# A change to a kernel

A Trainium2 kernel in raw Bass. Each change is traced through the code before it is run; then its result is given, and at the end why.

## The inputs

From the reference program:

~~~python
kernel_name = 'mk_flamingo_gated_d4_seqx_r8_c74a87'
~~~

The reference program's inputs, by name, type and shape:

~~~text
x: float32 [16, 128, 256]
ctx_2048: float32 [16, 128, 256]
mask_BxS2_bk0: bool [16, 128]
g_xattn: float32 [4]
g_ffn: float32 [4]
L0_xattn_decay: float32 []
L0_xattn_W_in: float32 [256, 256]
L0_xattn_b_in: float32 [256]
L0_xattn_W_out: float32 [256, 256]
L0_xattn_b_out: float32 [256]
L0_xattn_gamma: float32 [256]
L0_xattn_beta: float32 [256]
L0_ffn_weight: float32 [256, 256]
L0_ffn_scale_weight: float32 [256]
L0_ffn_bias: float32 [256]
L1_ffn_router_w: float32 [16, 256]
L1_ffn_w_gate: float32 [16, 256, 176]
L1_ffn_w_up: float32 [16, 256, 176]
L1_ffn_w_down: float32 [16, 176, 256]
L1_ffn_sh_gate: float32 [256, 704]
L1_ffn_sh_up: float32 [256, 704]
L1_ffn_sh_down: float32 [704, 256]
L1_ffn_sh_gate_w: float32 [256, 1]
L2_xattn_Wq: float32 [256, 256]
L2_xattn_Wk: float32 [256, 256]
L2_xattn_Wv: float32 [256, 256]
L2_ffn_wa: float32 [256, 16]
L2_ffn_rg: float32 [16, 256, 128]
L2_ffn_rgb: float32 [16, 128]
L2_ffn_rw1: float32 [16, 256, 128]
L2_ffn_rb1: float32 [16, 128]
L2_ffn_rw2: float32 [16, 128, 256]
L2_ffn_rb2: float32 [16, 256]
L2_ffn_sg: float32 [2, 256, 128]
L2_ffn_sgb: float32 [2, 128]
L2_ffn_sw1: float32 [2, 256, 128]
L2_ffn_sb1: float32 [2, 128]
L2_ffn_sw2: float32 [2, 128, 256]
L2_ffn_sb2: float32 [2, 256]
L3_xattn_gamma: float32 []
L3_ffn_gate_weight: float32 [16, 256]
L3_ffn_expert_bias: float32 [16]
L3_ffn_gate_proj: float32 [16, 128, 256]
L3_ffn_up_proj: float32 [16, 128, 256]
L3_ffn_down_proj: float32 [16, 256, 128]
L3_ffn_shared_gate: float32 [128, 256]
L3_ffn_shared_up: float32 [128, 256]
L3_ffn_shared_down: float32 [256, 128]
~~~

## The kernel

This version passes the check below. Parts that the changes do not touch are left out, as marked.

~~~python
import itertools
from contextlib import ExitStack
import concourse.bass as bass
from concourse import mybir
F32 = mybir.dt.float32
BF16 = mybir.dt.bfloat16
I32 = mybir.dt.int32
U8 = mybir.dt.uint8
ALU = mybir.AluOpType
ACT = mybir.ActivationFunctionType
AX = mybir.AxisListType
ds = bass.ds
P = 128
NB = 16
D = 256
C = D // P
NE = 16
W = D + 8
# ... lines 19 to 26 left out
PACKED = (("g_xattn", 4), ("g_ffn", 4), ("decay", 1), ("l0_bin", C), ("l0_gamma", D), ("l0_beta", D),
# ... lines 28 to 31 left out
class Chain:
    def __init__(self, eng, sem, base=0):
        self.eng, self.sem, self.base, self.n = eng, sem, base, 0
    def __call__(self, ins):
        ins.then_inc(self.sem, 1)
        self.n += 1
        self.eng.wait_ge(self.sem, self.base + self.n)
        return ins
def flat(ap):
    return ap.rearrange("p a b -> p (a b)")
class At:
    def __init__(self, k, j=None, steps=NB // 2 - 1):
        self.k, self.j, self.steps = k, j, steps
        self.u = k % 2
    def count(self, each, plus=0):
        if self.j is None:
            return self.k * each + plus
        return self.j * (2 * each) + (self.k * each + plus)
# ... lines 50 to 71 left out
def each_batch_far(eng, body):
    steps = NB // 2 - 2
# ... lines 74 to 83 left out
def _build(nc, io, top):
# ... lines 85 to 87 left out
    bank = [top.enter_context(nc.psum_tensor(f"bank{i}", [P, 512], F32)) for i in range(8)]
    x = sb("x", [P, NB, D])
    xn_wide = sb("xn_wide", [P, NB, W])
# ... lines 91 to 95 left out
    ones = sb("ones", [P, P])
    neg_half = sb("neg_half", [P, 64])
    stats = sb("stats", [P, NB, 6])
    var = sb("var", [P, 2, NB])
# ... lines 100 to 102 left out
    rstd = sb("rstd", [P, NB])
# ... lines 104 to 106 left out
    xs_wide = sb("xs_wide", [P, 2, W])
    xs = xs_wide[:, :, 0:D]
# ... lines 109 to 115 left out
    gbias = sb("gbias", [P, NE * 256], BF16)
# ... lines 117 to 130 left out
    slots_in, slots_out, bias_rows = io["slots_in"], io["slots_out"], io["bias_rows"]
    tg_x = sb("tg_x", [P, 4])
    tg_f = sb("tg_f", [P, 4])
    ZEROS = NE
    FIRST, LAST = 7, 12
    MIDDLE = 7
    ctxT_loaded, pack_loaded, late_loaded, rest_loaded = (
        top.enter_context(nc.semaphore(n)) for n in ("ctxT_loaded", "pack_loaded", "late_loaded", "rest_loaded"))
# ... lines 139 to 151 stand in the diff
        m = MOE[layer]
        n = m["E"] * C * 2 * m["I"]
        kp = m["I"] // m["parts"]
        gu = weights[:, 0:n].rearrange("p (e c i) -> p e c i", e=m["E"], c=C)
        routed_end = n + NE * m["parts"] * D
# ... lines 157 to 164 left out
    def kv_uses(home, end):
        return 16 * sum(kv_home[n] == home for n in range(end))
    def kv_place(home):
        return (row_space[:, 4 * D:6 * D], row_space[:, 6 * D:8 * D], flat(small["l0_win"]), flat(small["l0_wout"]),
                flat(small["l0_w"]))[home]
# ... lines 170 to 174 left out
    def kv_store(act, out, n):
# ... lines 176 to 181 left out
        act.dma_start(io["kv"][:, n, :], kv_place(home)).then_inc(kv_stored[home], 16)
    def load_experts(eng, layer):
        gu, dn, _, _, shared_dn = moe_views(layer)
        eng.dma_start(gu.rearrange("p e c i -> p (e c i)"), io[f"l{layer}_gu"]).then_inc(moe_loaded[layer - 1], 16)
        eng.dma_start(dn, io[f"l{layer}_dn"]).then_inc(moe_loaded[layer - 1], 16)
        eng.dma_start(shared_dn, io[f"l{layer}_sdn"]).then_inc(moe_loaded[layer - 1], 16)
    def carver(layer=None):
        names = [k for k, _ in PACKED]
        begin, end = (sum(n for _, n in PACKED[:names.index(k)]) for k in ("l0_gamma", "l1_router"))
        space, at, limit = (pack, [begin], end) if layer == 1 else (weights, [18 * (C * 2 * 128 + D)], WEIGHTS)
# ... lines 192 to 204 left out
    def pack_span(first, last):
        names = [k for k, _ in PACKED]
        begin, end = (sum(n for _, n in PACKED[:names.index(k) + i]) for i, k in enumerate((first, last)))
        return pack[:, begin:end]
    w_kv = pack_span("l2_wk", "l2_wv").rearrange("p (s c d) -> p s c d", s=2, c=C)
    def setup_and_decay(measure, root, stats_ready, rooted, zeroed):
        with ExitStack() as st:
            sem = lambda n: nc.alloc_semaphore(f"l0a_{n}")
            x_in = [sem(f"x_in{i}") for i in range(4)]
            ctx_in = [sem(f"ctx_in{i}") for i in range(4)]
            (cleared, gates_ready, own, cw_ready, based, beta_added, sums_done, sumT_ready, in_done, inT_ready,
             s_done, s_copied, spread, summed, g_ready, x_ready, w_ready, xs_cleared) = (
                sem(n) for n in ("cleared", "gates", "own", "cw", "based", "beta", "sums", "sumT", "in", "inT",
# ... lines 218 to 232 left out
            first = sum(n for _, n in PACKED[:[k for k, _ in PACKED].index("l0_scale")])
            quarter = lambda i: slice(4 * i, 4 * i + 4)
            w = small["l0_w"]
            block = st.enter_context(nc.Block())
            @block.sync
            def _(sp):
                for i in range(4):
                    sp.dma_start(x[:, quarter(i)], io["x"][:, quarter(i)]).then_inc(x_in[i], 16)
                for i in range(4):
                    sp.dma_start(ctx[:, quarter(i)], io["ctx"][:, quarter(i)]).then_inc(ctx_in[i], 16)
# ... lines 243 to 249 stand in the diff
                act.dma_start(pack[:, first:], io["pack"][:, first:]).then_inc(late_loaded, 16)
                act.dma_start(small["mask"][:], io["mask"]).then_inc(rest_loaded, 16)
                act.dma_start(small["l2_b2"][:], io["l2_b2"]).then_inc(rest_loaded, 16)
                act.wait_ge(pack_loaded, 16)
                nc.scalar.activation(K[:], small["decay"], ACT.Exp, scale=-1.0).then_inc(gates_ready, 1)
# ... lines 255 to 265 left out
            def _(pool):
                nc.gpsimd.memset(ident[:], 0.0).then_inc(cleared, 1)
                nc.gpsimd.memset(ones[:], 1.0).then_inc(cleared, 1)
                nc.gpsimd.memset(neg_half[:], -0.5).then_inc(cleared, 1)
                pool.iota(numbers_i[:], pattern=[[1, ROUTED]], base=0, channel_multiplier=0).then_inc(cleared, 1)
                pool.iota(lanes_i[:], pattern=[[0, 4]], base=1, channel_multiplier=1).then_inc(cleared, 1)
                pool.iota(base_i[:], pattern=[[NB * P, NE]], base=1, channel_multiplier=0).then_inc(cleared, 1)
                pool.iota(token_i[:], pattern=[[4 * P, NB], [1, 4]], base=-int(FAR), channel_multiplier=4
                          ).then_inc(cleared, 1)
                pool.iota(spare_i[:], pattern=[[P, 8]], base=4 * NB * P - int(FAR), channel_multiplier=1
                          ).then_inc(cleared, 1)
                pool.wait_ge(cleared, 8)
                nc.gpsimd.affine_select(out=ident[:], in_=ident[:], compare_op=ALU.not_equal, fill=1.0, base=0,
                                        pattern=[[-1, P]], channel_multiplier=1).then_inc(cleared, 1)
                nc.gpsimd.memset(xs_wide[:], 0.0).then_inc(xs_cleared, 1)
# ... lines 281 to 303 left out
            def _(dve):
# ... lines 305 to 315 left out
                dve.wait_ge(cleared, 9)
# ... lines 317 to 320 left out
                dve.sem_inc(cw_ready, 1)
# ... lines 322 to 366 left out
                for b in range(NB):
# ... lines 368 to 370 left out
                    nc.vector.scalar_tensor_tensor(x[:, b, :], xn[:, b, :], rstd[:, b:b + 1], x[:, b, :], ALU.mult,
# ... lines 372 to 376 left out
            def _(pe):
                pe.wait_ge(cw_ready, 1)
                nc.tensor.matmul(bank[0][:, 32:33], ones[:], cw[:, 0:1], start=True, stop=True)
# ... lines 380 to 397 left out
                nc.tensor.matmul(bank[1][0:NB, D:2 * D], ones[0:1, 0:NB], small["l0_bout"][0:1, :], start=False,
                                 stop=True).then_inc(s_done, 1)
                pe.wait_ge(s_copied, 1)
                for b in range(NB):
                    if b >= 4:
                        pe.wait_ge(summed, b - 3)
                    nc.tensor.matmul(bank[2 + b % 4][:, 0:D], ident[0:NB, b:b + 1].broadcast_to([NB, P]), summary,
# ... lines 405 to 411 left out
    def linear(measure, root, stats_ready, rooted, kept, blocked):
        with ExitStack() as st:
            sem = lambda n: nc.alloc_semaphore(f"l0f_{n}")
            normed, turned, xT_ready, y_ready, biased, added, own = (
                sem(n) for n in ("normed", "turned", "xT", "y", "biased", "added", "own"))
            block = st.enter_context(nc.Block())
# ... lines 418 to 424 stand in the diff
            def _(pool):
                for b in range(NB):
                    pool.wait_ge(normed, b + 1)
                    nc.gpsimd.tensor_tensor(x[:, b, :], x[:, b, :], small["l0_bias"], ALU.add).then_inc(biased, 1)
# ... lines 429 to 436 left out
            def _(pe):
                def turn(b):
                    pe.wait_ge(normed, b + 1)
                    if b >= 2:
                        pe.wait_ge(xT_ready, b - 1)
# ... lines 442 to 445 left out
                for b in range(NB):
                    if b + 1 < NB:
                        turn(b + 1)
                    pe.wait_ge(xT_ready, b + 1)
# ... lines 450 to 458 left out
            def _(act):
                def norm(b):
                    nc.scalar.activation(xn[:, b, :], x[:, b, :], ACT.Identity, bias=offset[:, b:b + 1],
                                         scale=rstd[:, b:b + 1]).then_inc(normed, 1)
                for b in range(3):
                    norm(b)
                for b in range(NB):
# ... lines 466 to 468 left out
                    nc.scalar.copy(flat(xT[:, b % 2]), XT[b % 2][:, 0:D]).then_inc(xT_ready, 1)
# ... lines 470 to 491 left out
    def masked_attention(measure, root, stats_ready, rooted, kept, blocked):
        carve = carver(1)
        with ExitStack() as st:
            sem = lambda n: nc.alloc_semaphore(f"l1a_{n}")
            (normed, turned, xT_ready, s_ready, m_ready, shift_ready, exp_ready, e_turned, eT_ready, y_ready, own,
# ... lines 497 to 504 left out
            bias_raw = carve([P, NE * 2])
            bias_part = [carve([P, NE]).bitcast(BF16) for _ in range(3)]
            b_in, b_parted, b_own, b_out, b_back = (sem(n) for n in ("b_in", "b_part", "b_own", "b_out", "b_back"))
            block = st.enter_context(nc.Block())
            XT, S, ET, Y = bank[0:2], bank[2:4], bank[4:6], bank[6:8]
            def there(b):
# ... lines 511 to 530 stand in the diff
                    if i < 2:
                        pool.wait_ge(b_parted, i + 1)
                        step(nc.gpsimd.tensor_tensor(bias_raw, bias_raw, bias_part[i], ALU.subtract))
                nc.gpsimd.memset(gbias[:], 0.0).then_inc(b_parted, 1)
                nc.gpsimd.memset(three_ones[:], 0.0).then_inc(b_parted, 1)
# ... lines 536 to 544 stand in the diff
                def turn(b):
                    pe.wait_ge(normed, b + 1)
                    if b >= 2:
                        pe.wait_ge(xT_ready, b - 1)
                    for c in range(C):
                        last = nc.tensor.transpose(XT[b % 2][:, c * P:(c + 1) * P], xn[:, b, c * P:(c + 1) * P], ident[:])
                    last.then_inc(turned, 1)
                def scores(b):
                    pe.wait_ge(xT_ready, b + 1)
# ... lines 554 to 583 left out
            def _(act):
                def norm(b):
                    nc.scalar.activation(xn[:, b, :], x[:, b, :], ACT.Identity, bias=offset[:, b:b + 1],
                                         scale=rstd[:, b:b + 1]).then_inc(normed, 1)
                def copy_x(b):
# ... lines 589 to 591 left out
                    nc.scalar.copy(flat(xT[:, b % 2]), XT[b % 2][:, 0:D]).then_inc(xT_ready, 1)
# ... lines 593 to 658 left out
    def many_heads(tiles, scattered):
        H, HD, G, W, N = 32, 8, 4, 32, 8
        ROOT_SCALE = 8192.0
        carve = carver()
        with ExitStack() as st:
# ... lines 664 to 674 stand in the diff
            of_token = slots_out[0:NB * P * 4].rearrange("(t p i) d -> p t i d", p=P, i=4)
            sq = flat(small["l0_win"])
            qk = small["l0_wout"]
            pvT = flat(small["l0_w"])
            mean = [carve([P, 2 * H]) for _ in range(2)]
# ... lines 680 to 684 left out
            v = [carve([P, C, G * 4, W]) for _ in range(2)]
# ... lines 686 to 695 left out
            per_token = lambda a: a.rearrange("p (t e) -> p t e", t=NB)
            rt = dict(rep=per_token(spare[:, 0:NB * PAD]), row=spare[:, NB * PAD:(PAD + 2) * NB].rearrange(
                "p (i t) -> p i t", i=2), prob=per_token(spare2[:, 0:NB * PAD]), before=spare2[:, NB * PAD:NB * PAD + P],
                sel=carve([P, NB, NE]), acc=carve([P, NE * MIDDLE]), go_on=carve([P, NE * MIDDLE]), tiles=tiles,
                lg=second_logits)
# ... lines 701 to 707 stand in the diff
            place = lambda c: slice(2 * HD * c, 2 * HD * c + HD)
            iterations = range(-6, NB + 3)
            def there(b):
                return 0 <= b < NB
            @block.sync
            def _(sp):
                for b in range(NB):
                    if b >= 2:
                        sp.wait_ge(row_added, 4 * (b - 1))
                    sp.dma_start(rows[:, b % 2], of_token[:, b]).then_inc(ready[b % 2], 16)
                    for n in ((), (0, 1), ())[b] if b < 3 else (b - 1,):
                        if n < KV_HEADS.start:
                            sp.dma_start(kv[:, n], io["kv"][:, n, :].rearrange("p (s d) -> p s d", s=2)
                                         ).then_inc(kv_in[n % 4], 16)
                gu, dn, _, _, shared_dn = moe_views(2)
                gu, each = flat(gu.rearrange("p e c i -> p e (c i)")), C * 2 * MOE[2]["I"]
                sp.dma_start(gu[:, NB * each:], io["l2_gu"][:, NB * each:]).then_inc(moe_loaded[1], 16)
                sp.dma_start(shared_dn, io["l2_sdn"]).then_inc(moe_loaded[1], 16)
                sp.dma_start(dn, io["l2_dn"]).then_inc(moe_loaded[1], 16)
                for t0, t1 in ((0, 12), (12, NB)):
                    sp.wait_ge(scaled, 2 * t1)
                    sp.wait_ge(v_ready, C * t1)
                    sp.dma_start(gu[:, t0 * each:t1 * each], io["l2_gu"][:, t0 * each:t1 * each]
                                 ).then_inc(moe_loaded[1], 16)
            @block.gpsimd
            def _(pool):
                nc.gpsimd.memset(rowmask[:], 1.0).then_inc(mask_ready, 1)
                for i in range(2):
                    nc.gpsimd.memset(v[i][:], 0.0).then_inc(mask_ready, 1)
                pool.wait_ge(mask_ready, 3)
                for i in range(2):
                    for c in range(C):
                        nc.gpsimd.memset(v[i][:, c, :, 2 * HD * c + HD], 1.0).then_inc(mask_ready, 1)
                pool.wait_ge(mask_ready, 7)
                for g in range(G):
                    rm = rowmask[32 * g:32 * g + 32]
                    nc.gpsimd.affine_select(out=rm, in_=rm, compare_op=ALU.is_ge, fill=0.0, base=0,
                                            pattern=[[-HD, 4]], channel_multiplier=1).then_inc(mask_ready, 1)
                pool.wait_ge(mask_ready, 11)
                for g in range(G):
                    rm = rowmask[32 * g:32 * g + 32]
                    nc.gpsimd.affine_select(out=rm, in_=rm, compare_op=ALU.is_ge, fill=0.0, base=HD - 1,
                                            pattern=[[HD, 4]], channel_multiplier=-1).then_inc(mask_ready, 1)
                pool.wait_ge(mask_ready, 15)
                make_before(pool, rt, tri_ready)
                step = Chain(pool, pool_own)
                def scatter(t, i):
                    if (t, i) == (0, 0):
                        pool.wait_ge(placed, 2)
                    pool.indirect_dma_start(out=slots_in, in_=xn_wide[:, t, :], in_offset=None,
# ... lines 758 to 760 left out
                def rstds(b):
                    pool.wait_ge(var_ready, b + 5)
                    nc.gpsimd.tensor_tensor(rr[:, b % 2, :], vv[:, b % 2, :], neg_half[:, 0:2],
                                            ALU.pow).then_inc(rstd_ready, 1)
# ... lines 765 to 788 left out
            def _(pe):
                def small_results_taken(b):
                    if there(b - 3):
                        pe.wait_ge(l_ready, b - 2)
                    else:
                        pe.wait_ge(xT_ready, b + 4)
                    if b == count_in:
                        pe.wait_ge(cnt_copied, 1)
# ... lines 797 to 812 left out
                def values(b, c):
# ... lines 814 to 818 left out
                    for g in range(G):
                        for j in range(4):
                            last = nc.tensor.matmul(PV[W * j:W * j + W, g * P:(g + 1) * P],
                                                    v[b % 2][:, c, 4 * g + j, :], e[:, G * c + g, j, :],
                                                    start=(c == 0 and g == 0), stop=(c == C - 1),
                                                    skip_group_check=True, tile_position=(0, W * j))
                    last.then_inc(pv_done, 1)
                def turn_qk(b):
# ... lines 827 to 829 left out
                    else:
                        pe.wait_ge(xT_ready, 2)
# ... lines 832 to 841 left out
                def turn_x(b):
# ... lines 843 to 846 left out
                    elif b == -2:
                        pe.wait_ge(xT_ready, 1)
# ... lines 849 to 851 left out
                            last = nc.tensor.transpose(T[:, c * P:(c + 1) * P], xs[:, (b + 3) % 2, c * P:(c + 1) * P],
                                                       ident[:])
                    if there(b - 3):
                        pe.wait_ge(r_normed, b - 2)
                        for c in range(C):
# ... lines 857 to 872 stand in the diff
                    last.then_inc(lg_ready, 1)
                def project(b):
                    pe.wait_ge(xT_ready, b + 1)
                    if b >= 2:
# ... lines 877 to 880 left out
                for b in iterations:
# ... lines 882 to 889 left out
                    if there(b):
                        scores(b, 1)
                    if there(b + 3) or there(b - 3):
                        turn_x(b)
# ... lines 894 to 902 stand in the diff
                    act.wait_ge(s_ready, N * b + G * c + g + 1)
                    if g == 0 and b:
                        act.wait_ge(pv_done, C * (b - 1) + c + 1)
                    nc.scalar.activation(e[:, G * c + g].rearrange("p j q -> p (j q)"), S[g][:], ACT.Exp,
# ... lines 907 to 912 left out
                def copy_x(b):
# ... lines 914 to 919 left out
                    nc.scalar.copy(xxT[:, half].rearrange("p i q -> p (i q)"),
                                   T[:, half.start * D:half.stop * D]).then_inc(xT_ready, 1)
                def copy_v(b):
# ... lines 923 to 929 left out
                    if there(b - 3):
                        act.wait_ge(lg_ready, b - 2)
                        nc.scalar.activation(second_logits[:, b - 3, :], T[:, D:D + NE], ACT.Exp, scale=-1.0
                                             ).then_inc(l_ready, 1)
# ... lines 934 to 941 left out
                for n in KV_HEADS:
                    act.wait_ge(kv_done, n + 1)
                    nc.scalar.copy(flat(kv[:, n]), S[n % 4][:]).then_inc(kv_copied, 1)
                act.wait_ge(mask_ready, 7)
                act.wait_ge(kv_copied, NB)
                for b in iterations:
# ... lines 948 to 958 stand in the diff
            @block.vector
            def _(dve):
                nc.vector.memset(mv[:], 1.0).then_inc(cleared, 1)
                nc.vector.memset(rt["prob"], FILL).then_inc(cleared, 1)
                nc.vector.memset(best[:], FILL).then_inc(cleared, 1)
                dve.wait_ge(cleared, 3)
                dve.wait_ge(mask_ready, 15)
                def add_row(b, i):
                    if i == 0:
                        dve.wait_ge(ready[b % 2], 16 * (b // 2 + 1))
                    else:
                        dve.wait_ge(row_added, 4 * b + i)
                    nc.vector.scalar_tensor_tensor(x[:, b, :], rows[:, b % 2, i, :], weight[:, b, i:i + 1],
                                                   x[:, b, :], ALU.mult, ALU.add).then_inc(row_added, 1)
                means = itertools.count(1)
                def moments(sides, at):
                    for _, b in sides:
                        nc.vector.bn_stats(stats[:, b, :], x[:, b, :]).then_inc(mean_ready, 1)
                    for side, b in sides:
                        dve.wait_ge(mean_ready, next(means))
                        nc.vector.bn_aggr(mv[:, at % 2, side, :], stats[:, b, :]).then_inc(mean_ready, 1)
                    dve.wait_ge(mean_ready, [next(means) for _ in sides][-1])
                    nc.vector.tensor_scalar(vv[:, at % 2, :], mv[:, at % 2, :, 1], LN_EPS, None, ALU.add
                                            ).then_inc(var_ready, 1)
# ... lines 983 to 987 left out
                def route_norm(b):
                    nc.vector.tensor_scalar(xn[:, b, :], x[:, b, :], mv[:, b % 2, 1, 0:1], rr[:, b % 2, 1:2],
                                            ALU.subtract, ALU.mult).then_inc(r_normed, 1)
                def squares_sum(b):
# ... lines 992 to 994 left out
                    nc.vector.tensor_reduce(mean[b % 2][:], sq.rearrange("p (h d) -> p h d", d=HD), AX.X,
                                            ALU.add).then_inc(own, 1)
                def mean_of_squares(b):
                    m = mean[b % 2]
                    dve.wait_ge(own, b + 1)
                    nc.vector.tensor_scalar(m[:], m[:], 1.0 / HD, 1e-6, ALU.mult, ALU.add).then_inc(sum_ready, 1)
                def scale(b, i):
# ... lines 1002 to 1006 left out
                    nc.vector.tensor_tensor(qk[:, i].rearrange("p (h d) -> p h d", h=H),
                                            raw.rearrange("p (h d) -> p h d", d=HD),
                                            rn[b % 2][:, i * H:(i + 1) * H].unsqueeze(2).broadcast_to([P, H, HD]),
                                            ALU.mult).then_inc(scaled, 1)
                def spread(b):
# ... lines 1012 to 1014 left out
                    nc.vector.tensor_tensor(qm[b % 2][:],
                                            T[:, 0:D].rearrange("p (c q) -> p c q", c=C).unsqueeze(2)
                                            .broadcast_to([P, C, 4, P]),
                                            rowmask[:].unsqueeze(1).unsqueeze(3).broadcast_to([P, C, 4, P]),
                                            ALU.mult).then_inc(q_spread, 1)
                    nc.vector.tensor_copy(flat(kT[b % 2]), T[:, D:2 * D]).then_inc(k_ready, 1)
# ... lines 1021 to 1024 left out
                def divide(b):
                    dve.wait_ge(i_ready, b + 1)
                    nc.vector.tensor_tensor(o[:].rearrange("p (c k) d -> p k c d", c=C),
                                            each[:, :, 0:HD].rearrange("p (k c) d -> p k c d", c=C),
                                            inv[:].rearrange("p (k c) -> p k c", c=C).unsqueeze(3)
                                            .broadcast_to([P, 4 * G, C, HD]), ALU.mult).then_inc(o_ready, 1)
                def finish(b):
                    dve.wait_ge(o_ready, b + 1)
                    nc.vector.scalar_tensor_tensor(x[:, b, :], flat(o), tg_x[:, 2:3], x[:, b, :], ALU.mult,
                                                   ALU.add).then_inc(added, 1)
                route_step = Chain(dve, route_own)
                def choosing():
                    dve.wait_ge(l_ready, MIDDLE)
# ... lines 1038 to 1055 stand in the diff
                    if there(b + 4):
                        norm(b + 4)
                    if there(b - 2):
# ... lines 1059 to 1065 stand in the diff
                        scale(b + 1, 0)
                    if there(b + 2):
# ... lines 1068 to 1086 stand in the diff
                        add_row(b + 5, 2)
                    if there(b - 1):
                        divide(b - 1)
                    if there(b + 5):
# ... lines 1091 to 1097 stand in the diff
                    if there(b + 5):
                        dve.wait_ge(row_added, 4 * (b + 6))
                        sides.append((0, b + 5))
                    if there(b - 1):
                        dve.wait_ge(added, b)
# ... lines 1103 to 1108 stand in the diff
        carve = carver()
        with ExitStack() as st:
            sem = lambda n: nc.alloc_semaphore(f"l3a_{n}")
            (factors, normed, k_ready, v_ready, s_ready, m_ready, m_turned, xm_ready, st_ready, e_ready, pv_done,
             pv_copied, o_turned, i_ready, o_ready, back, added, mask_ready, cleared, own, measured, var_ready,
             rooted, r_normed, r_turned, rx_ready, l_ready, l_taken, tri_ready, marked, sel_ready, counted, cnt_copied,
             route_own, placed, pool_own, padded, c_turned, c_copied, bias_ready, b_added, joined, scaled, summed, head_var, late_own,
             late_rooted) = (
                sem(n) for n in ("f", "normed", "k", "v", "s", "m", "mt", "xm", "st", "e", "pv", "pvc", "ot", "i", "o",
                                 "back", "added", "mk", "clr", "own", "meas", "rvar", "rooted", "rnormed", "rturned",
                                 "rx", "l", "ltaken", "tri", "marked", "sel", "counted", "cntc", "rown", "placed",
# ... lines 1120 to 1140 left out
            count_in = (11, 15)
            scatter_in = {12: 4, 13: 6, 14: 6, 15: 20}
# ... lines 1143 to 1149 left out
            block = st.enter_context(nc.Block(no_gpsimd_drain=True))
# ... lines 1151 to 1168 left out
            def scores_at(t):
                first = t + AHEAD
# ... lines 1171 to 1177 left out
            def steps():
                for t in range(-AHEAD, N * (NB + 2) + 2):
                    yield t, t // N, t % N
            def there(b):
                return 0 <= b < NB
# ... lines 1183 to 1190 left out
            def _(pool):
# ... lines 1192 to 1214 left out
                nc.gpsimd.memset(half[:], 1.0).then_inc(mask_ready, 1)
                nc.gpsimd.memset(minus[:], 0.0).then_inc(mask_ready, 1)
                for i in range(2):
                    nc.gpsimd.memset(v[i][:], 1.0).then_inc(mask_ready, 1)
                pool.wait_ge(mask_ready, 4)
                for g in range(G):
                    rows = slice(32 * g, 32 * g + 32)
                    nc.gpsimd.affine_select(out=half[rows], in_=half[rows], compare_op=ALU.is_ge, fill=0.0, base=0,
                                            pattern=[[-HD, 2]], channel_multiplier=1).then_inc(mask_ready, 1)
                    nc.gpsimd.affine_select(out=minus[rows], in_=minus[rows], compare_op=ALU.not_equal, fill=-1.0,
                                            base=-HD, pattern=[[HD, 2]], channel_multiplier=1).then_inc(mask_ready, 1)
                pool.wait_ge(mask_ready, 4 + 2 * G)
                for g in range(G):
                    rows = slice(32 * g, 32 * g + 32)
                    nc.gpsimd.affine_select(out=half[rows], in_=half[rows], compare_op=ALU.is_ge, fill=0.0,
                                            base=HD - 1, pattern=[[HD, 2]], channel_multiplier=-1
                                            ).then_inc(mask_ready, 1)
                pool.wait_ge(mask_ready, 4 + 3 * G)
# ... lines 1233 to 1254 left out
                def roots(r):
                    pool.wait_ge(var_ready, r + 1)
                    if r >= 2:
                        pool.wait_ge(r_normed, r - 1)
# ... lines 1259 to 1261 left out
                def scatter(t, i):
                    if i == 0 and t in (0, FIRST):
                        pool.wait_ge(placed, 2 if t == 0 else 4)
# ... lines 1265 to 1290 left out
            def _(pe):
                def logits_taken(b):
                    if there(b - 3):
                        pe.wait_ge(l_taken, b - 2)
                    if b in count_in:
                        pe.wait_ge(cnt_copied, count_in.index(b) + 1)
                def turn_routed(r):
                    pe.wait_ge(r_normed, r + 1)
# ... lines 1299 to 1301 left out
                def logits(r):
# ... lines 1303 to 1306 left out
                    last.then_inc(l_ready, 1)
                def count(g):
                    chosen = rt["sel"][:, slice(*groups[g])]
                    n = NE * (groups[g][1] - groups[g][0])
                    pe.wait_ge(tri_ready, 2)
                    pe.wait_ge(sel_ready, g + 1)
                    nc.tensor.matmul(T[:, L + NE:L + NE + n], rt["before"][:], flat(chosen), start=True, stop=True)
                    nc.tensor.matmul(T[:, L + NE + n:L + NE + 2 * n].rearrange("p (e t) -> p e t", e=NE), ones[:],
                                     chosen.rearrange("p t e -> p e t"), start=True, stop=True).then_inc(counted, 1)
# ... lines 1316 to 1717 left out
    def place_tokens(layer, dve, step, rt, t0, t1, counted, PRE, CNT, placed):
# ... lines 1719 to 1726 left out
        dve.wait_ge(*counted)
# ... lines 1728 to 1741 left out
        nc.vector.tensor_scalar(row_in[:, sl, 0:k], best[:, sl, 0:k], -1.0, None, ALU.add).then_inc(placed, 1)
        nc.vector.tensor_scalar(xn_wide[:, sl, D:D + 4], best[:, sl, 0:4], TAG * layer, None, ALU.add).then_inc(placed, 1)
        yield
    def rank_experts(layer, dve, step, rt):
        routed = shape_of(layer)[1]
        count, cum, spare = (rt["tiles"][:, i, :] for i in range(3))
# ... lines 1748 to 1792 left out
    def make_before(pool, rt, tri_ready):
        nc.gpsimd.memset(rt["before"][:], 1.0).then_inc(tri_ready, 1)
        pool.wait_ge(tri_ready, 1)
        nc.gpsimd.affine_select(out=rt["before"][:], in_=rt["before"][:], compare_op=ALU.is_gt, fill=0.0, base=0,
                                pattern=[[1, P]], channel_multiplier=-1).then_inc(tri_ready, 1)
    def mixture(layer, rt, carve, t0, scattered, late=0):
        m = MOE[layer]
        I, parts = m["I"], m["parts"]
# ... lines 1801 to 1808 left out
        with ExitStack() as st:
            sem = lambda n: nc.alloc_semaphore(f"m{layer}_{n}")
# ... lines 1811 to 1818 left out
            route_own, sel_ready, counted, tri_ready, placed, tiles_listed = (
                sem(n) for n in ("r_own", "sel", "counted", "tri", "placed", "tiles"))
            normed, f_turned, f_xT, l_ready, taken, to_act, act_done, marked = (
# ... lines 1822 to 1832 left out
            block = st.enter_context(nc.Block(no_gpsimd_drain=True))
# ... lines 1834 to 1861 left out
            class Tile:
# ... lines 1863 to 1866 left out
                def there(self):
                    return self.j is not None or 0 <= self.c < total
                def count(self, plus=1):
                    return self.c + plus if self.j is None else self.j * U + (self.c + plus)
# ... lines 1871 to 1880 left out
            def each_step(eng, step):
                for c in range(U):
                    step(Tile(c))
                with eng.Fori(0, turns) as j:
# ... lines 1885 to 1889 left out
            def _(pool):
                if layer < 3:
                    make_before(pool, rt, tri_ready)
# ... lines 1893 to 1895 left out
                if layer == 1:
                    pool.wait_ge(zeroed, 16 * ZEROS)
                for t in range(t0 - late // k, NB):
                    if t in [g[0] for g in groups]:
                        pool.wait_ge(placed, 2 * [g[0] for g in groups].index(t) + 2)
                    for i in range(k):
                        if layer < 3 and i % 2 == 0:
                            pool.wait_ge(sh_gated, send_from + ((t - t0) * k + i) // 2)
                        pool.indirect_dma_start(out=slots_in, in_=xn_wide[:, t, :], in_offset=None,
                                                out_offset=bass.IndirectOffsetOnAxis(ap=row_in[:, t, i:i + 1], axis=0)
                                                ).then_inc(scattered, 16)
                for n in range(total):
                    pool.wait_ge(y_copied, n + 3)
                    pool.wait_ge(places, n + 1)
                    pool.indirect_dma_start(out=slots_out, in_=y[:, n % U, :], in_offset=None,
                                            out_offset=bass.IndirectOffsetOnAxis(ap=y_rows[:, n % U:n % U + 1], axis=0)
# ... lines 1912 to 1919 stand in the diff
                    sp.reg_load(held, n.of(tile_block))
                    at = sp.snap(held, min_val=0, max_val=NE * NB - 1)
                    if n.j is not None:
                        sp.wait_ge(turned, n.count(1 - U))
                        sp.wait_ge(picked, n.count(1 - U))
# ... lines 1925 to 1933 left out
            def _(pe):
# ... lines 1935 to 1944 left out
                def logits(b):
# ... lines 1946 to 1951 left out
                    last.then_inc(l_ready, 1)
# ... lines 1953 to 2013 left out
                def count(g):
                    if layer < 3:
                        pe.wait_ge(tri_ready, 2)
                    pe.wait_ge(sel_ready, g + 1)
                    if g:
                        pe.wait_ge(placed, 2 * g)
                    chosen = rt["sel"][:, slice(*groups[g])]
                    nc.tensor.matmul(PRE[g].rearrange("p t e -> p (t e)"), rt["before"][:], flat(chosen), start=True,
                                     stop=True)
                    nc.tensor.matmul(CNT[g], ones[:], chosen.rearrange("p t e -> p e t"), start=True,
                                     stop=True).then_inc(counted, 1)
                turn_pair(0)
                for n in range(len(chunks) + 2):
# ... lines 2027 to 2044 left out
                    if n == list_at:
                        pe.wait_ge(ranked, 1)
                        nc.tensor.matmul(LIST, ones[0:NE, :], ranks_of(rt)[2], start=True, stop=True).then_inc(listed, 1)
# ... lines 2048 to 2064 left out
                def gate_up(n, e):
                    out = GU[n.c % 2][:, 0:2 * I]
                    pe.wait_ge(xT_ready, n.count())
# ... lines 2068 to 2073 left out
                def turn_h(n):
                    pe.wait_ge(h_ready, n.count())
# ... lines 2076 to 2079 left out
                def down(n, e):
                    pe.wait_ge(hT_ready, n.count())
                    pe.wait_ge(y_copied, n.count())
# ... lines 2083 to 2099 left out
            def _(act):
                lg = rt["lg"]
                def front_copy(b):
                    act.wait_ge(f_turned, b + 1)
                    if b >= 2:
                        act.wait_ge(l_ready, b - 1 if b < ahead else b)
                    nc.scalar.copy(flat(front_x(b)), front_T(b)[:, 0:D]).then_inc(f_xT, 1)
# ... lines 2107 to 2113 left out
                if not fronted:
                    act.wait_ge(l_ready, ahead)
                    for home in (0, 1):
                        act.wait_ge(kv_stored[home], kv_uses(home, KV_ATTENTION.stop))
                def copy_pair(p):
# ... lines 2119 to 2121 left out
                    nc.scalar.copy(flat(sh_x[p % sh_sets]), s_XT[:]).then_inc(sh_xT, 1)
# ... lines 2123 to 2168 left out
            def _(dve):
# ... lines 2170 to 2233 left out
                choice, placement = ([part(g) for g in range(len(groups))] for part in (choosing, placing))
# ... lines 2235 to 2285 left out
                def hidden(n):
                    dve.wait_ge(sg_ready, n.count())
                    nc.vector.tensor_tensor(h[:, n.c % 2, :], h[:, n.c % 2, :], GU[n.c % 2][:, I:2 * I],
                                            ALU.mult).then_inc(h_ready, 1)
                def copy_y(n):
                    dve.wait_ge(y_ready, n.count())
# ... lines 2292 to 2299 left out
                def add_up(n):
                    dve.wait_ge(picked, n.count())
                    nc.vector.tensor_reduce(place[:, n.c % 4:n.c % 4 + 1], found[:, n.c % 2, :], AX.X,
                                            ALU.add).then_inc(totalled, 1)
                def put(n):
                    u = n.c % U
                    dve.wait_ge(totalled, n.count())
# ... lines 2307 to 2315 left out
    def combine_last():
        n = 4
        with ExitStack() as st:
            sem = lambda n: nc.alloc_semaphore(f"c3_{n}")
# ... lines 2320 to 2330 left out
            def _(act):
                for t in range(0, NB, 2):
                    act.wait_ge(added, place(t + 1, n - 1))
                    act.dma_start(io["out"][:, t:t + 2, :], x[:, t:t + 2, :]).then_inc(out_stored, 16)
# ... lines 2335 to 2361 left out
    def front():
        with nc.cleanup_on_exit():
# ... lines 2364 to 2367 left out
            def measure(dve, i):
# ... lines 2369 to 2371 left out
                nc.vector.tensor_tensor(var[:, 0, s], stats[:, s, 1], stats[:, s, 4], ALU.subtract).then_inc(mean_own, 1)
                nc.vector.tensor_tensor(var[:, 1, s], stats[:, s, 2], stats[:, s, 5], ALU.add).then_inc(mean_own, 1)
                dve.wait_ge(mean_own, 6 * i + 3)
                nc.vector.tensor_tensor(var[:, 0, s], var[:, 0, s], var[:, 0, s], ALU.mult).then_inc(mean_own, 1)
                nc.vector.tensor_scalar(var[:, 1, s], var[:, 1, s], 1.0 / D, LN_EPS, ALU.mult, ALU.add).then_inc(mean_own, 1)
# ... lines 2377 to 2380 left out
            def root(pool, i):
                s = half(i)
                pool.wait_ge(measured, i + 1)
                nc.gpsimd.tensor_tensor(rstd[:, s], var[:, 1, s], neg_half[:, 0:8], ALU.pow).then_inc(rooted, 1)
                pool.wait_ge(rooted, 2 * i + 1)
                nc.gpsimd.tensor_tensor(offset[:, s], nmean[:, s], rstd[:, s], ALU.mult).then_inc(rooted, 1)
# ... lines 2387 to 2392 left out
def kernel(**inputs):
# ... lines 2394 to 2415 left out
    arrays = {
        "x": i["x"].transpose(1, 0, 2), "ctx": i["ctx_2048"].transpose(1, 0, 2),
        "ctxT": i["ctx_2048"].reshape(NB, P, C, P).transpose(3, 0, 2, 1),
        "mask": np.broadcast_to(i["mask_BxS2_bk0"][None], (P, NB, P)),
# ... lines 2420 to 2431 left out
        "l2_gub": np.concatenate([i["L2_ffn_rgb"], i["L2_ffn_rb1"]], axis=1).reshape(P, NE * 2),
# ... lines 2433 to 2446 left out
    io, sent = {}, {}
    for name, a in arrays.items():
        a = np.ascontiguousarray(a)
        sent[f"in_{name}"] = a
        io[name] = nc.dram_tensor(f"in_{name}", a.shape, mybir.dt.from_np(a.dtype), kind="ExternalInput").ap()
# ... lines 2452 to 2457 stand in the diff
    got = run(nc, [sent], core_ids=[0]).results[0]["out_x"]
    return got.transpose(1, 0, 2)
~~~

## The check

Each version is built for the chip and then run in the instruction-level simulator with its race detector on. The run must end, and the outputs must be finite and agree with the reference within bounds. A version can fail by a data race, a semaphore race, a deadlock, NaN or inf, wrong values, a read of memory that it has not written, or a refusal by the build. The simulator fills memory that was never written with NaN and refuses most reads of bytes that still belong to an earlier tile.

## Change 1, to the kernel above

~~~diff
--- before.py
+++ after.py
@@ -139,13 +139,14 @@
     moe_loaded = [top.enter_context(nc.semaphore(f"moe_loaded{i}")) for i in range(3)]
     out_stored = top.enter_context(nc.semaphore("out_stored"))
     zeroed = top.enter_context(nc.semaphore("zeroed"))
+    strip_ready = top.enter_context(nc.semaphore("strip_ready"))
     kv_done, kv_copied = (top.enter_context(nc.semaphore(n)) for n in ("kv_done", "kv_copied"))
     kv_stored = [top.enter_context(nc.semaphore(f"kv_stored{i}")) for i in range(5)]
-    def write_zeros(eng, first, end):
-        of_block = slots_in.rearrange("(t p) d -> p t d", p=P)
-        for e in range(first, end):
-            eng.dma_start(of_block[:, e * NB:(e + 1) * NB, :], xs_wide[:, 0:1, :].broadcast_to([P, NB, W])
-                          ).then_inc(zeroed, 16)
+    def write_zeros(eng):
+        of_block = slots_in.rearrange("(b p t) d -> b p (t d)", p=P, t=NB)
+        strip = io["zeros"].rearrange("(a n) -> a n", a=1).broadcast_to([P, NB * W])
+        for e in range(NE):
+            eng.dma_start(of_block[e], strip).then_inc(zeroed, 16)
     MOE = {1: dict(E=20, I=176, parts=2, k=4, E_I=704), 2: dict(E=18, I=128, parts=1, k=2, E_I=256),
            3: dict(E=17, I=128, parts=1, k=4, E_I=128)}
     def moe_views(layer):
@@ -243,7 +244,8 @@
                 sp.dma_start(ctxT[:], io["ctxT"]).then_inc(ctxT_loaded, 16)
                 load_experts(sp, 1)
                 sp.wait_ge(xs_cleared, 1)
-                write_zeros(sp, 0, 2)
+                sp.dma_start(io["zeros"].rearrange("(a n) -> a n", a=NB // 2), flat(xs_wide[0:NB // 2])
+                             ).then_inc(strip_ready, 16)
             @block.scalar
             def _(act):
                 act.dma_start(pack[:, 0:first], io["pack"][:, 0:first]).then_inc(pack_loaded, 16)
@@ -418,7 +420,8 @@
             XT, Y = bank[0:2], bank[2:6]
             @block.sync
             def _(sp):
-                write_zeros(sp, 2, 7)
+                sp.wait_ge(strip_ready, 16)
+                write_zeros(sp)
                 for home in (2, 3):
                     sp.wait_ge(kv_stored[home], kv_uses(home, KV_SETUP.stop))
             @block.gpsimd
@@ -511,20 +514,12 @@
                 return 0 <= b < NB
             @block.sync
             def _(sp):
-                sp.dma_start(bias_raw, io["l2_gub"]).then_inc(b_in, 16)
-                for i in range(3):
-                    sp.wait_ge(b_parted, i + 1)
-                    sp.dma_start(bias_rows[i].rearrange("(p j) -> p j", j=NE * 2), bias_part[i]).then_inc(b_out, 16)
-                sp.wait_ge(b_out, 48)
-                sp.wait_ge(b_parted, 7)
-                sp.dma_start(gbias[0:3], bias_rows).then_inc(b_back, 16)
-                write_zeros(sp, 7, 10)
-                sp.wait_ge(b_back, 16)
                 for home in (3, 4):
                     sp.wait_ge(kv_stored[home], kv_uses(home, KV_LINEAR.stop))
             @block.gpsimd
             def _(pool):
                 step = Chain(pool, b_own)
+                pool.dma_start(bias_raw, io["l2_gub"]).then_inc(b_in, 16)
                 pool.wait_ge(b_in, 16)
                 for i in range(3):
                     nc.gpsimd.tensor_copy(bias_part[i], bias_raw).then_inc(b_parted, 1)
@@ -536,9 +531,13 @@
                 pool.wait_ge(b_parted, 5)
                 nc.gpsimd.memset(three_ones[0:3], 1.0).then_inc(b_parted, 1)
                 pool.wait_ge(b_parted, 6)
-                pool.sem_inc(b_parted, 1)
+                for i in range(3):
+                    pool.dma_start(bias_rows[i].rearrange("(p j) -> p j", j=NE * 2), bias_part[i]).then_inc(b_out, 16)
+                pool.wait_ge(b_out, 48)
+                pool.dma_start(gbias[0:3], bias_rows).then_inc(b_back, 16)
                 root(pool, 8)
                 root(pool, 9)
+                pool.wait_ge(b_back, 16)
             @block.tensor
             def _(pe):
                 pe.wait_ge(ctxT_loaded, 16)
@@ -664,11 +663,11 @@
             sem = lambda n: nc.alloc_semaphore(f"l2a_{n}")
             (normed, turned, xT_ready, p_ready, squared, sum_ready, root_ready, scaled, qk_turned, q_spread, k_ready,
              lg_ready, v_ready, s_ready, e_ready, pv_done, pvT_ready, turned_back, i_ready, o_ready, added, own,
-             pool_own, tri_ready, sel_ready, cnt_copied, placed, route_own, mask_ready, row_added, var_ready, rstd_ready, mean_ready, l_ready, r_normed, cleared) = (
+             pool_own, tri_ready, sel_ready, cnt_copied, placed, route_own, mask_ready, row_added, var_ready, rstd_ready, mean_ready, l_ready, r_normed, cleared, counted) = (
                 sem(n) for n in ("normed", "turned", "xT", "p", "sq", "sum", "root", "scaled", "qkt", "q", "k", "lg",
                                  "v", "s", "e", "pv", "pvT", "back", "i", "o", "added", "own", "pown", "tri", "sel",
                                  "cntc", "placed", "rown", "mk", "rowadd",
-                                 "var", "rstd", "mean", "lready", "rnormed", "clr"))
+                                 "var", "rstd", "mean", "lready", "rnormed", "clr", "counted"))
             ready = [sem(f"ready{u}") for u in range(2)]
             kv_in = [sem(f"kv_in{i}") for i in range(4)]
             kv = weights[:, 0:NB * 2 * D].rearrange("p (t s d) -> p t s d", t=NB, s=2)
@@ -701,7 +700,7 @@
             n_counts = NE * MIDDLE
             counts = spare[:, 0:2 * n_counts]
             count_in = MIDDLE + 4
-            scatter_in = {count_in + 2: 2, count_in + 3: 4, count_in + 4: 4, count_in + 5: 4}
+            scatter_in = {count_in + 3: 4, count_in + 4: 4, count_in + 5: 4, count_in + 6: 2}
             assert sum(scatter_in.values()) == 2 * MIDDLE
             block = st.enter_context(nc.Block(no_gpsimd_drain=True))
             S, PV, PROJ, T = bank[0:4], bank[4], bank[5:7], bank[7]
@@ -857,16 +856,19 @@
                             last = nc.tensor.transpose(T[:, D + c * P:D + (c + 1) * P],
                                                        xn[:, b - 3, c * P:(c + 1) * P], ident[:])
                     last.then_inc(turned, 1)
-                def count_and_route(b):
-                    pe.wait_ge(xT_ready, b + 4)
+                def count(b):
                     if b == count_in:
+                        pe.wait_ge(l_ready, b - 2)
                         chosen = rt["sel"][:, 0:MIDDLE]
                         pe.wait_ge(tri_ready, 2)
                         pe.wait_ge(sel_ready, 1)
                         nc.tensor.matmul(T[:, D + NE:D + NE + n_counts], rt["before"], flat(chosen), start=True,
                                          stop=True)
                         nc.tensor.matmul(T[:, D + NE + n_counts:D + NE + 2 * n_counts].rearrange(
-                            "p (e t) -> p e t", e=NE), ones[:], chosen.rearrange("p t e -> p e t"), start=True, stop=True)
+                            "p (e t) -> p e t", e=NE), ones[:], chosen.rearrange("p t e -> p e t"), start=True, stop=True
+                            ).then_inc(counted, 1)
+                def route_logits(b):
+                    pe.wait_ge(xT_ready, b + 4)
                     for c in range(C):
                         last = nc.tensor.matmul(T[:, D:D + NE], xT[:, 1, c, :], router[:, c, :], start=(c == 0),
                                                 stop=(c == C - 1))
@@ -894,9 +896,10 @@
                     if there(b):
                         values(b, 0)
                     if there(b - 3):
-                        count_and_route(b)
+                        route_logits(b)
                     if there(b + 3):
                         project(b + 3)
+                    count(b)
             @block.scalar
             def _(act):
                 def exps(b, c, g):
@@ -948,11 +951,11 @@
                     for n in range(N):
                         if there(b):
                             exps(b, *divmod(n, G))
-                        if n == 0 and there(b - 1):
+                        if n == 2 and there(b - 1):
                             copy_sums(b - 1)
-                        if n == 4 and (there(b + 3) or there(b - 3)):
+                        if n == 6 and (there(b + 3) or there(b - 3)):
                             copy_x(b)
-                        if n == 6 and (there(b + 1) or there(b - 3)):
+                        if n == 7 and (there(b + 1) or there(b - 3)):
                             copy_v(b)
                     if there(b + 3):
                         square(b + 3)
@@ -1038,18 +1041,17 @@
                     yield from sigmoid_scores(route_step, rt, 0, MIDDLE)
                     yield from choose(2, dve, route_step, rt, 0, MIDDLE, sel_ready)
                 def placing():
-                    dve.wait_ge(l_ready, count_in - 2)
+                    dve.wait_ge(counted, 1)
                     nc.vector.tensor_copy(counts, T[:, D + NE:D + NE + 2 * n_counts]).then_inc(cnt_copied, 1)
+                    yield
                     yield from place_tokens(2, dve, route_step, rt, 0, MIDDLE, (cnt_copied, 1),
                                             counts[:, 0:n_counts].rearrange("p (t e) -> p t e", e=NE),
                                             counts[:, n_counts:2 * n_counts].rearrange("p (e t) -> p e t", e=NE), placed)
                     yield from share_out(2, route_step, rt, 0, MIDDLE)
                 choice, placement = choosing(), placing()
-                def route(b):
-                    if count_in - 2 < b <= count_in:
-                        next(choice, None)
-                    if b > count_in:
-                        next(placement, None)
+                def some(steps, n):
+                    for _ in itertools.islice(steps, n):
+                        pass
                 def norms(b):
                     if -4 <= b <= NB + 1:
                         dve.wait_ge(rstd_ready, b + 5)
@@ -1059,7 +1061,7 @@
                         route_norm(b - 2)
                 for b in iterations:
                     if b == count_in + 1:
-                        route(b)
+                        next(placement)
                     if there(b + 2):
                         squares_sum(b + 2)
                     if there(b + 1):
@@ -1068,19 +1070,13 @@
                         mean_of_squares(b + 2)
                     if there(b + 1):
                         scale(b + 1, 1)
-                    route(b)
                     for i in range(2):
                         if there(b + 5):
                             add_row(b + 5, i)
                     if b < -1:
                         norms(b)
-                    route(b)
                     if there(b + 1):
                         spread(b + 1)
-                    route(b)
-                    if b == count_in:
-                        for _ in choice:
-                            pass
                     if there(b - 1):
                         invert(b - 1)
                     if there(b + 5):
@@ -1091,7 +1087,8 @@
                         add_row(b + 5, 3)
                     if there(b - 1):
                         finish(b - 1)
-                    route(b)
+                    if b == count_in:
+                        some(choice, None)
                     if b >= -1:
                         norms(b)
                     sides = []
@@ -1103,6 +1100,11 @@
                         sides.append((1, b - 1))
                     if sides:
                         moments(sides, b + 1)
+                    if b == count_in - 1:
+                        some(choice, 3)
+                    if b > count_in:
+                        some(placement, {1: 2, 2: 3}.get(b - count_in, 1))
+                some(placement, None)
     def channel_heads(rt, scattered):
         H, HD, L = 8, 16, D
         G, N, AHEAD, SB, TB = 4, 8, 14, 3, 3
@@ -1912,8 +1914,6 @@
                                             ).then_inc(stored[n % U], 16)
             @block.sync
             def _(sp):
-                if layer == 1:
-                    write_zeros(sp, 10, ZEROS)
                 held = sp.alloc_register(f"block{layer}")
                 blocks = slots_in.rearrange("(b p) d -> p b d", p=P)
                 def load(n):
@@ -2452,6 +2452,7 @@
     io["out"] = nc.dram_tensor("out_x", [P, NB, D], F32, kind="ExternalOutput").ap()
     io["slots_in"] = nc.dram_tensor("slots_in", [NE * NB * P, W], F32, kind="Internal").ap()
     io["slots_out"] = nc.dram_tensor("slots_out", [ROUTED * P, D], F32, kind="Internal").ap()
+    io["zeros"] = nc.dram_tensor("zeros", [NB * W], F32, kind="Internal").ap()
     io["kv"] = nc.dram_tensor("kv", [P, NB, 2 * D], F32, kind="Internal").ap()
     io["bias_rows"] = nc.dram_tensor("bias_rows", [3, NE * 2 * P], BF16, kind="Internal").ap()
     build(nc, io)
~~~

### Trace

1. Hunks in order.
- Top: new semaphore `strip_ready`. `write_zeros(eng)` now sends all `NE` blocks from DRAM `io["zeros"]` instead of from `xs_wide`.
- Setup, sync: one DMA `xs_wide[0:8]` -> `io["zeros"]`.
- Linear, sync: wait `strip_ready`, then 16 zero DMAs on `zeroed`.
- Masked attention: the bias DMAs (`b_in`, `b_out`, `b_back`) move from SP to Pool. `sem_inc(b_parted)` and the wait for 7 go.
- Many heads: semaphore `counted`; `scatter_in` is shifted; `count` is split from `route_logits` (bank 7); the ACT copies are shifted; the DVE routing steps are re-spread.
- Mixture: zero writes removed. Driver: DRAM tensor `zeros`.

2. Zero shapes. `slots_in` has 16*16*128 = 32768 rows of W = 264. With p=128 and t=16, "(b p t) d -> b p (t d)" gives b = 16, each [128, 4224]. `zeros` holds NB*W = 4224 elements, viewed as [1, 4224] and broadcast to [128, 4224]. The strip write has destination [8, 528] and source `flat(xs_wide[0:8])` = [8, 2*264]. The 16 blocks cover every row once, and a DMA source may repeat.

3. Who writes `zeros` before it is read? Pool's `memset(xs_wide[:], 0.0).then_inc(xs_cleared, 1)`, then `sp.wait_ge(xs_cleared, 1)`, the DMA incrementing `strip_ready` by 16, and `sp.wait_ge(strip_ready, 16)` ahead of `write_zeros(sp)`. The Trainium skill's DMA page says that only the full completion count shows data has landed, and the full 16 is awaited.

4. Does the scatter into `slots_in` still follow the zeros? `if layer == 1: pool.wait_ge(zeroed, 16 * ZEROS)` needs 256, and 16 DMAs give 16*16 = 256. All increments are needed, so a partial count cannot satisfy it. The old code read slot 0 of `xs_wide` as zeros as late as mixture 1, so for that slot the shorter read of the new version meets no earlier overwrite.

5. Bias work on Pool. `pool.dma_start(bias_raw, ...)`, wait `b_in` 16. The copies take `b_parted` to 1, 2, 3, with each subtract chained through `b_own` before the next copy. The memsets of `gbias` and `three_ones` make 4 and 5, and `three_ones[0:3]` makes 6. Can a DMA read `bias_part[2]` early? `pool.wait_ge(b_parted, 6)` needs every increment, the third copy's included. Three DMAs give `b_out` 48, which is awaited in full before `gbias[0:3]` is loaded from `bias_rows`, so DRAM read after write is ordered. The `gbias` memset is also under the 6. The removed seventh increment had its only printed wait in the removed SP code. Lines 554 to 583 and 593 to 658 are left out, so no other waiter can be seen.

6. Are the operands legal on SWDGE? `bias_rows[i]` has 4096 bf16 as [128, 32]; `bias_part[i]` is [128, 16] fp32 bitcast to [128, 32] bf16. No cast, and no PSUM. `root(pool, 8)` now runs after the DMA round trips, which depend on no engine waiting for `rooted`, so there is only delay.

7. PE `count(11)`. `count_in` = 11, `n_counts` = 112, columns 272 to 495 of bank 7. Could ACT be reading that bank? Reader `copy_x(11)` is covered by `route_logits(11)` waiting `xT_ready` 15. The logits reader of `copy_v(11)` brings `l_ready` to 9, and `pe.wait_ge(l_ready, b - 2)` asks for 9. DVE `spread(12)` reads T; the wait by which `turn_x(11)` follows it is in omitted lines 843 to 846, and that path is not altered. Clearing bits with `start=True` loses nothing, as every T group is complete.

8. DVE reads the counts: `dve.wait_ge(counted, 1)` at the top of b = 12. The increment is on the second matmul, and matmuls complete in order. Is anyone else on bank 7? ACT finished before `count` began. PE's next T write is `turn_qk(13)` in trip 12. `small_results_taken(b)` at 11 waits `cnt_copied` 1, but its call sites are left out. The printed fallback `xT_ready, 2` for `turn_qk(0)` equals `small_results_taken(-2)`'s b + 4, which fits an argument two behind, hence 11 for `turn_qk(13)`. A call inside trip 11 does not fit.

9. Cycle between PE and DVE at trip 11? `count(11)` waits `sel_ready` 1. DVE issues the selection after `finish(10)` and before `norms(11)`. Up to there it needs `turn_qk(12)`, the turn back of 10 and `project(13)`, all PE work earlier than the end of trip 11. `count` comes after `project(14)`, whose `xT_ready` 15 comes from `copy_x(11)`. That uses r_normed 9, produced by `route_norm(8)` in DVE trip 10. No cycle.
`some(choice, 3)` at the end of b = 10 waits `l_ready` 7, which is `copy_v(9)`, already reachable. Logits 0 to 6 are then in place.

10. ACT order. Trip b: exps 0, 1, 2, `copy_sums(b-1)`, exps 3 to 6, `copy_x`, exp 7, `copy_v`. Exps 0 to 2 need `scores(b, 0)`, which the old exp 0 already needed ahead of `copy_sums`. Exps 5 and 6 need `scores(b, 1)`, issued before `turn_x(b)`. Exp 7 also needs `scores(b, 1)`, ahead of `route_logits(b)`. `pv_done` 2(b-1)+2 at n = 4 was needed before `copy_x` in the old order too. At b = 17 and 18 no exps run and the copies keep their order. `copy_v` at n = 7 waits for nothing after `project(b+3)`.

11. Scatter schedule. {14: 4, 15: 4, 16: 4, 17: 2} sums to 14 = 2*7, and range(-6, 19) contains all keys. Pool's first scatter waits `placed` 2. DVE steps: the bare `yield` takes the first `next`, then 2 in trip 12 and 3 in trip 13 leave up to five steps for `place_tokens` before `norms(14)`, and a sixth at the end of trip 14. If it needed more than that, Pool would hold back `rstds(15)` and stop both. The old schedule gave five in trip 12 before scattering in 13, the same five. The yield count is in omitted lines 1728 to 1741, so this is not closed from print.

12. Leftover steps. `some(placement, None)` runs the remainder inside the block. `counts` lies on `spare`, overlapping `rep`; `some(choice, None)` at b = 11 ends the use of `rep` before the copy at b = 12. The copy increments `cnt_copied`, which `place_tokens` awaits. Both tuples of names gain one entry.

13. Forecast. No printed line gives an unordered pair, a short count or an illegal operand. The riskiest new access is the count matmul into bank 7 beside ACT's logits read, closed by `pe.wait_ge(l_ready, b - 2)`. The remaining doubt is the step count of `place_tokens` against Pool's wait at trip 14, which would be a deadlock. A pass is expected.

Verdict before the run: it passes the check (chance of passing: 82 in 100).

### Result

The version passed the check. It also gave the right result on a Trainium2 chip.

## Why change 1 passed

A near version failed with a data race:

~~~text
PsumBankConflict: PSUM bank conflict (core 0): Activation READ(bank7) and the earlier PE WRITE(bank7) both use PSUM bank 7, partitions 0-31, and nothing orders them: the earlier instruction is PE instruction #1967 and engine Activation is only synchronized with PE instructions through #1963.
Prior Instruction I-5757 :  PE Matmult out=[dt.float32@bank7_set+384:[[512, 128], [1, 112]]] in=[dt.float32@weights_set+23156:[[23808, 128], [1, 16], [16, 7]], dt.float32@ones_set:[[128, 128], [1, 128]]] start_tensor_calc=True stop_tensor_calc=True tile_size=(128, 128) tile_position=(0, 0)  update:S[l2a_counted]++1
[cut]
~~~

From that version to this one:

~~~diff
--- before.py
+++ after.py
@@ -859,4 +859,5 @@
                 def count(b):
                     if b == count_in:
+                        pe.wait_ge(l_ready, b - 2)
                         chosen = rt["sel"][:, 0:MIDDLE]
                         pe.wait_ge(tri_ready, 2)
~~~

The place that could most easily have broken is bank 7 at trip 11. There `count(b)` writes the counts with two PE matmuls, while ACT reads the logits `T[:, D:D + NE]` of the same bank in `copy_v`. `count(b)` comes after `project(b + 3)`, and ACT's read waits only for `lg_ready`, which `route_logits(b)` raises earlier. That wait therefore does not cover the count matmuls.

The line that keeps it right is `pe.wait_ge(l_ready, b - 2)`. It asks for 9, and the logits activation of `copy_v(11)` is the ninth increment of `l_ready`.

The near version lacks just that line. Its message names a PE matmult into bank 7 at offset 384 with 112 columns that updates `l2a_counted`. Since D + NE + `n_counts` = 256 + 16 + 112 = 384, it is the second count matmul, PE #1967. Activation was synchronized only through #1963. The ACT instruction is not printed; it is likely the logits read of `copy_v(11)`.

The columns differ (256 to 271 against 272 to 495), but the Trainium skill's PSUM page says that two engines collide on one bank and quadrant even at disjoint columns. The rule comes from that page and from the message. The near version on a chip: not run.

The trace in hindsight. The forecast was right. Step 7 decided it: it asked whether ACT could be reading bank 7 and closed that with `l_ready` 9, the very line that the near version lacks. Steps 7, 8 and 11 leaned on left-out lines: the wait in `turn_x` after DVE's `spread(12)`, the call sites of `small_results_taken`, and the number of yields in `place_tokens`. The pass settles that the scatters behind `placed` 2 cause no deadlock; the checker run shows no conflict on bank 7 between the counts, DVE's copy and the next PE write. The correct chip result agrees, though one run does not prove the order.

To carry over. When a PE write into a shared PSUM bank is moved behind the matmul whose semaphore releases another engine's read of that bank and quadrant, check that the write and that read are ordered, as here by PE first waiting for the read's own completion, even if the columns are disjoint.
